# A change to a kernel

A Trainium2 kernel in raw Bass. Each change is traced through the code before it is run; then its result is given, and at the end why.

## The inputs

The reference program's inputs, by name, type and shape:

~~~text
x: float32 [2, 512, 128]
ctx_1024: float32 [2, 77, 128]
L0_attn_w_q: float32 [128, 64]
L0_attn_w_k: float32 [128, 64]
L0_attn_w_v1: float32 [128, 64]
L0_attn_w_v2: float32 [64, 128]
L0_xattn_Wq: float32 [128, 128]
L0_xattn_bq: float32 [128]
L0_xattn_Wk: float32 [128, 128]
L0_xattn_bk: float32 [128]
L0_xattn_Wv: float32 [128, 128]
L0_xattn_bv: float32 [128]
L0_xattn_Wp: float32 [128, 128]
L0_xattn_bp: float32 [128]
L0_ffn_rw1: float32 [128, 128]
L0_ffn_rb1: float32 [128]
L0_ffn_rw2: float32 [128, 8]
L0_ffn_rb2: float32 [8]
L0_ffn_ew1: float32 [8, 128, 256]
L0_ffn_eb1: float32 [8, 256]
L0_ffn_ew2: float32 [8, 256, 128]
L0_ffn_eb2: float32 [8, 128]
~~~

## The kernel

This version passes the check below.

~~~python
import concourse.bass as bass
from concourse import mybir
B, S, D = 2, 512, 128
P = 128
NT = S // P
KD = 64
TC = 77
NH, HD = 16, 8
HG = 4
NG = NH // HG
GR = HG * HD
REPS = 3
QR = REPS * GR
MR = 2 * HG
GK = HG * TC
NC = 3
CR = -(-GK // NC)
CROWS = [min(CR, GK - c * CR) for c in range(NC)]
NE, FH, TOPK = 8, 256, 2
FC = FH // P
NU = NE * FC
EPS = 1e-5
MASKED = -3.0e38
S1_ORDER = """S00 S01 M00 P10 M01 T00 S02 S10 M02 M10 A00 T01 S03 R00 M03 S11 M11 A01 R01 T02 T10 A02 R02 S12
 M12 T03 A10 R10 A03 R03 N00 N01 T11 S13 M13 A11 R11 N02 T12 X01 A12 Q00 R12 T13 Q01 A13 R13 Q02 Q03 L00 N10
 L01 N11 N12 X11"""
GROUP_ORDER = "00 01 02 03 10 11 12 13"
MORE_QUERIES = {1: [(1, 0)], 2: [(1, 1), (1, 2)], 3: [(1, 3)]}
PARTS2 = dict(a=["attend2:0"], b=["attend2:1"], c=["attend2:2", "den_copy"], d=["attend2:3"], e=["attend2:4"],
              f=["attend2:5", "num_copy"], T=["den_T", "den_inverse"], K=["den_back", "y_scale"],
              P=["project", "residual2"], N=["norm3:0", "norm3:1"], M=["norm3:2"],
              Z=["t_T:2", "t_copy:2", "t_lo"], R=["router", "router_tanh", "router_gate"],
              G=["logits", "top2:0", "tanh"], H=["top2:1"], W=["weights_T", "weights_copy", "weights_split"],
              x=["hidden:0", "silu:0"], y=["hidden:1", "silu:1"], z=["hidden:2", "silu:2"])
TAIL_FILL = {5: "a0 b0 c0 d0 e0 f0 T0", 6: "K0 P0 N0", 7: "M0", 8: "a1 Z0 b1 R0 c1 x0 G0 d1 H0 y0 e1 z0 f1 W0"}
NS = 3
C_ID, C_CAUSAL, C_HMASK, C_VMASK, C_IOTA = 0, 128, 256, 260, 272
C_PICK = 280
C_END = 288
X_WQ, X_WK, X_WV, X_WP = 0, 384, 768, 896
X_BQ, X_BV, X_BP, X_END = 1024, 1028, 1156, 1284
F_RW1, F_RW2, F_RB1, F_EB1, F_RB2, F_END = 0, 128, 136, 137, 153, 161
def schedule():
    out = []
    def add(b, *steps):
        for step in steps:
            name, _, i = step.partition(":")
            out.append((name, b, int(i or 0)))
    def tile1(k, b, n, what):
        steps = {"S": ("scores1",), "M": ("rowmax1", "exp1"), "T": ("probs_T", "probs_copy"),
                 "A": ("attend1",), "R": ("rowinv", "residual1", "stats1")}[what]
        add(b, *(f"{s}:{n}" for s in steps))
    units = [(int(u[0]), int(u[1])) for u in GROUP_ORDER.split()]
    def unit(k, name, i=0, per=1):
        if 0 <= k < len(units):
            b, j = units[k]
            out.append((name, b, per * j + i))
    def queries(b, j):
        add(b, f"query:{j}", f"query_hi:{j}", f"query_lo:{j}")
    def slot(k, *more):
        def scores(i):
            unit(k + 1, "scores2", i, NT)
            unit(k + 1, "rowmax2", i, NT)
        def probs(c):
            unit(k - 1, "keyscores2", c, NC)
            unit(k - 1, "exp2", c, NC)
        probs(0)
        scores(0)
        probs(1)
        scores(1)
        unit(k, "maxima_T")
        unit(k, "maxima_row")
        for at in more:
            queries(*at)
        scores(2)
        probs(2)
        scores(3)
        unit(k + 1, "max_split")
    add(0, "norm1:0", "norm1:1", "context_T", "context_copy", "keys", "keys_hi", "values")
    add(1, "norm1:1")
    add(0, "x_T:0", "x_copy:0", "keys_lo", "value_rows")
    add(1, "keys", "keys_hi", "keys_lo")
    add(0, "project1", "g_copy", "val_copy")
    for what in S1_ORDER.split():
        kind, b, n = what[0], int(what[1]), int(what[2])
        if kind == "P":
            add(b, "x_T:0", "x_copy:0", "values", "value_rows", "project1", "g_copy", "val_copy")
        elif kind == "N":
            add(b, f"norm2:{n}")
        elif kind == "X":
            add(b, "x_T:1", "x_copy:1")
        elif kind == "Q":
            queries(b, n)
        elif kind == "L":
            slot(n - 1)
        else:
            tile1(0, b, n, kind)
    for k in range(1, len(units) + 1):
        slot(k, *MORE_QUERIES.get(k, ()))
        for step in TAIL_FILL.get(k, "").split():
            add(int(step[-1]), *PARTS2[step[:-1]])
    def finish2(b):
        yield ["den_T", "den_inverse"]
        yield ["den_back", "y_scale"]
        yield ["project", "residual2"]
        for part in range(3):
            yield [f"norm3:{part}"]
        for part in "Z R x G H y z W".split():
            yield PARTS2[part]
    def experts(b):
        yield ["weight_row:0", "scale:0"]
        for u in range(NU):
            step = []
            if u + 1 < NU:
                if (u + 1) % FC == 0:
                    step.append(f"weight_row:{(u + 1) // FC}")
                step.append(f"scale:{u + 1}")
            if 3 <= u + 2 < NU:
                step += [f"hidden:{u + 2}", f"silu:{u + 2}"]
            step.append(f"expert:{u}")
            yield step
        yield ["y_copy", "finish", "add_rows"]
    first = list(experts(0))
    second = list(finish2(1)) + list(experts(1))
    for n in range(max(len(first), len(second))):
        for b, steps in ((0, first), (1, second)):
            if n < len(steps):
                add(b, *steps[n])
    return out
def uses(steps, kinds):
    count, use = [0] * B, {}
    for step, b, i in steps:
        if step in kinds:
            use[step, b, i] = count[b]
            count[b] += 1
    return use
def decoder_block(nc, x, ctx, consts, self_w, cross_w, bk_row, ffn_w, eb2, ew1, ew2, out):
    f32, f32r, bf16, u32, i32 = (mybir.dt.float32, mybir.dt.float32r, mybir.dt.bfloat16,
                                 mybir.dt.uint32, mybir.dt.int32)
    ALU, ACT, AX = mybir.AluOpType, mybir.ActivationFunctionType, mybir.AxisListType
    def sb(name, shape, dt=f32):
        return nc.alloc_sbuf_tensor(name, shape, dt)
    def sb2(name, shape, dt=f32):
        return [sb(f"{name}{b}", shape, dt) for b in range(B)]
    def sem(name):
        return nc.alloc_semaphore(name)
    def sem2(name):
        return [sem(f"{name}{b}") for b in range(B)]
    def r(ap):
        return ap.bitcast(f32r)
    x_sb = sb2("x_sb", [P, NT, D])
    cst = sb("cst", [P, C_END])
    ident = cst[:, C_ID:C_ID + P]
    ident_b = sb("ident_b", [P, P], bf16)
    causal_b = sb("causal_b", [P, P], bf16)
    selfw = sb("selfw", [KD, 4 * P])
    crossw = sb("crossw", [P, X_END])
    bkrow = sb("bkrow", [1, NG * QR + TC])
    ffnw = sb("ffnw", [P, F_END])
    eb2_sb = sb("eb2_sb", [NE, D])
    ctx_sb = sb("ctx_sb", [TC, B, D])
    w1_sb = sb("w1_sb", [P, NE, FH])
    w2_sb = sb("w2_sb", [P, NE, FC, D])
    w1_hi = sb("w1_hi", [P, NE, FH])
    w1_lo = sb("w1_lo", [P, NE, FH])
    stats = sb("stats", [P, 3, B, NT, 6])
    meanvar = sb("meanvar", [P, 3, B, NT, 2])
    ln_var = sb("ln_var", [P, 3, B, NT])
    ln_half = sb("ln_half", [P, 3, B, NT], i32)
    ln_root = sb("ln_root", [P, 3, 4, B, NT], i32)
    ln_tmp = sb("ln_tmp", [P, 3, 6, B, NT])
    xn = sb2("xn", [P, NT, D])
    a_sb = sb("a_sb", [P, P])
    w12 = sb("w12", [P, P])
    xT = sb2("xT", [P, S])
    gT = sb2("gT", [P, S])
    val = sb2("val", [P, NT, D])
    negmax = sb("negmax", [P, B, NT])
    rowsum = sb("rowsum", [P, B, NT])
    rowinv_sb = sb("rowinv", [P, B, NT])
    prob = [[sb(f"prob{b}_{i}", [P, (i + 1) * P]) for i in range(NT)] for b in range(B)]
    probT = [[sb(f"probT{b}_{i}", [P, (i + 1) * P]) for i in range(NT)] for b in range(B)]
    x1 = sb2("x1", [P, NT, D])
    x1b = sb2("x1b", [P, NT, D])
    ctxT = sb("ctxT", [P, B, HG, TC])
    k_split = sb2("k_split", [QR + MR, NG, TC])
    k_diag = sb2("k_diag", [QR + MR, NG, GK])
    v_rows = sb2("v_rows", [CR, NC, D])
    v_diag = sb2("v_diag", [CR, NC, D])
    ones_diag = sb("ones_diag", [CR, NC, GR])
    q_split = [[sb(f"q_split{b}_{j}", [QR + MR, S]) for j in range(NG)] for b in range(B)]
    max2 = sb("max2", [P, B, NG, NT, HG])
    max2_split = sb("max2_split", [P, B, NG, NT, MR])
    prob2 = [[sb(f"prob2_{b}_{n}", [P, S]) for n in range(NG * NC)] for b in range(B)]
    den_inv = sb("den_inv", [P, B, NT, NH])
    den_sb = [prob[b][NT - 1] for b in range(B)]
    num_sb = [probT[b][NT - 1] for b in range(B)]
    den_inv8, yT = val, gT
    x2 = x1b
    res = x_sb
    tT_hi = sb2("tT_hi", [P, S])
    tT_lo = sb2("tT_lo", [P, S])
    logits = sb("logits", [P, B, NT, NE])
    top8 = sb("top8", [P, B, NT, 8])
    top8_at = sb("top8_at", [P, B, NT, 8], u32)
    top_at = sb("top_at", [P, B, NT, TOPK])
    gap = sb("gap", [P, B, NT])
    gap_tanh = sb("gap_tanh", [P, B, NT])
    w_top = sb("w_top", [P, B, TOPK, NT])
    w_hot = sb("w_hot", [P, B, TOPK, NT, NE])
    w_part = sb("w_part", [P, B, TOPK, NT, NE])
    w_all = sb("w_all", [P, B, NT, NE])
    wT_split = sb2("wT_split", [32 + NE, S])
    pick = sb("pick", [32 + NE, NE])
    tT = [prob2[b][0] for b in range(B)]
    routT = [prob2[b][1] for b in range(B)]
    y_sb = [prob2[b][2] for b in range(B)]
    hid = [prob2[b][3:3 + NS] for b in range(B)]
    hidw = [prob2[b][3 + NS:3 + 2 * NS] for b in range(B)]
    wT = [prob2[b][3 + 2 * NS] for b in range(B)]
    out_sb = x1
    router_z, router_th = y_sb, [prob2[b][4 + 2 * NS] for b in range(B)]
    bank = [[nc.alloc_psum_tensor(f"bank{b}_{n}", [P, 512], f32) for n in range(4)] for b in range(B)]
    T, U, V, W = ([bank[b][n] for b in range(B)] for n in range(4))
    d_const, d_self, d_ctx, d_cross, d_bk, d_ffn, d_eb2, d_ew1, d_ew2, d_out = (
        sem(n) for n in ("d_const", "d_self", "d_ctx", "d_cross", "d_bk", "d_ffn", "d_eb2", "d_ew1",
                         "d_ew2", "d_out"))
    d_x = sem2("d_x")
    dve_step, pool_step, mask_ready, aw_mm, aw_ready, ctxT_mm, ctxT_ready, ones_ready, pick_ready, w1_ready = (
        sem(n) for n in ("dve_step", "pool_step", "mask_ready", "aw_mm", "aw_ready", "ctxT_mm",
                         "ctxT_ready", "ones_ready", "pick_ready", "w1_ready"))
    norm_ready, norm_T_mm, norm_T_ready = (sem2(n) for n in ("norm_ready", "norm_T_mm", "norm_T_ready"))
    g_mm, g_ready, v_mm, v_ready = (sem2(n) for n in ("g_mm", "g_ready", "v_mm", "v_ready"))
    k_mm, k_hi, k_lo, k_ready = (sem2(n) for n in ("k_mm", "k_hi", "k_lo", "k_ready"))
    v2_mm, v2_rows, v2_ready = (sem2(n) for n in ("v2_mm", "v2_rows", "v2_ready"))
    s_mm, s_max, p_ready = (sem2(n) for n in ("s_mm", "s_max", "p_ready"))
    pT_mm, pT_ready, o_mm, x1_ready, x1b_ready = (
        sem2(n) for n in ("pT_mm", "pT_ready", "o_mm", "x1_ready", "x1b_ready"))
    inv_ready, stat_ready, aggr_ready = (sem2(n) for n in ("inv_ready", "stat_ready", "aggr_ready"))
    q_mm, q_hi, vw_read = (sem2(n) for n in ("q_mm", "q_hi", "vw_read"))
    s2_mm, m_split, tu_mm, tu_read = (sem2(n) for n in ("s2_mm", "m_split", "tu_mm", "tu_read"))
    den_mm, num_mm, den_ready, num_ready, dT_mm, dinv_ready, rT_mm, yT_ready, wp_mm, x2_ready = (
        sem2(n) for n in ("den_mm", "num_mm", "den_ready", "num_ready", "dT_mm", "dinv_ready", "rT_mm", "yT_ready",
                          "wp_mm", "x2_ready"))
    res_ready, tT_hi_ready, tT_lo_ready, rout_tanh, rout_z, hid_mm, rout_ready, lg_mm, lg_ready, gap_ready, tanh_ready = (
        sem2(n) for n in ("res_ready", "tT_hi_ready", "tT_lo_ready", "rout_tanh", "rout_z", "hid_mm", "rout_ready", "lg_mm",
                          "lg_ready", "gap_ready", "tanh_ready"))
    w_ready, wT_mm, wT_full, wT_hi, wT_lo = (
        sem2(n) for n in ("w_ready", "wT_mm", "wT_full", "wT_hi", "wT_lo"))
    wb_mm, z_mm, silu_ready, hidw_ready, e_mm, y_ready, yo_mm, out_ready = (
        sem2(n) for n in ("wb_mm", "z_mm", "silu_ready", "hidw_ready", "e_mm", "y_ready", "yo_mm",
                          "out_ready"))
    SCHEDULE = schedule()
    vw_use = uses(SCHEDULE, ("query", "scores2"))
    tu_use = {at: n + 1 for at, n in uses(SCHEDULE, ("maxima_T", "keyscores2")).items()}
    x_rows = x.rearrange("b (t p) d -> p b t d", p=P)
    out_rows = out.rearrange("b (t p) d -> p b t d", p=P)
    with nc.Block() as block:
        @block.sync
        def _(sp):
            sp.dma_start(x_sb[0][:, :, :], x_rows[:, 0]).then_inc(d_x[0], 16)
            sp.dma_start(cst[:, :], consts).then_inc(d_const, 16)
            sp.dma_start(x_sb[1][:, :, :], x_rows[:, 1]).then_inc(d_x[1], 16)
            sp.dma_start(bkrow[:, :], bk_row).then_inc(d_bk, 16)
            sp.dma_start(w1_sb[:, :, :], ew1.rearrange("e d h -> d e h")).then_inc(d_ew1, 16)
            sp.dma_start(ffnw[:, :], ffn_w).then_inc(d_ffn, 16)
            sp.dma_start(eb2_sb[:, :], eb2).then_inc(d_eb2, 16)
            for b in range(B):
                sp.wait_ge(out_ready[b], 1)
                sp.dma_start(out_rows[:, b], out_sb[b][:, :, :]).then_inc(d_out, 16)
            sp.wait_ge(d_out, 16 * B)
        @block.gpsimd
        def _(pool):
            g = nc.gpsimd
            steps = [0]
            def link(ins):
                steps[0] += 1
                ins.then_inc(pool_step, 1)
                pool.wait_ge(pool_step, steps[0])
            for b in range(B):
                link(g.memset(k_split[b][QR:QR + MR, :, :], 1.0))
            for b in range(B):
                link(g.memset(wT_split[b][:, :], 0.0))
            pool.wait_ge(d_const, 16)
            g.tensor_copy(ident_b[:, :], ident).then_inc(mask_ready, 1)
            g.tensor_copy(causal_b[:, :], cst[:, C_CAUSAL:C_CAUSAL + P]).then_inc(mask_ready, 1)
            vmask = cst[0:CR, C_VMASK:C_VMASK + NC * HG]
            g.tensor_copy(ones_diag[:, :, :].rearrange("p c (h d) -> p (c h) d", d=HD),
                          vmask.unsqueeze(2).broadcast_to([CR, NC * HG, HD])).then_inc(ones_ready, 1)
            hmask = cst[0:QR + MR, C_HMASK:C_HMASK + HG]
            for b in range(B):
                pool.wait_ge(k_lo[b], 1)
                for j in range(NG):
                    g.tensor_tensor(
                        r(k_diag[b][:, j, :]).rearrange("p (h t) -> p h t", h=HG),
                        k_split[b][:, j, :].unsqueeze(1).broadcast_to([QR + MR, HG, TC]),
                        hmask.unsqueeze(2).broadcast_to([QR + MR, HG, TC]), ALU.mult).then_inc(k_ready[b], 1)
            for b in range(B):
                for c in range(NC):
                    k = CROWS[c]
                    pool.wait_ge(v2_rows[b], c + 1)
                    g.tensor_tensor(
                        v_diag[b][0:k, c, :].rearrange("p (j h d) -> p j h d", j=NG, h=HG),
                        v_rows[b][0:k, c, :].rearrange("p (j h d) -> p j h d", j=NG, h=HG),
                        vmask[0:k, c * HG:(c + 1) * HG].unsqueeze(1).unsqueeze(3)
                        .broadcast_to([k, NG, HG, HD]), ALU.mult).then_inc(v2_ready[b], 1)
            g.tensor_copy(r(pick[:, :]), cst[0:32 + NE, C_PICK:C_PICK + NE]).then_inc(pick_ready, 1)
            pool.wait_ge(d_ew1, 16)
            for e in range(NE):
                link(g.tensor_copy(r(w1_hi[:, e, :]), w1_sb[:, e, :]))
                g.tensor_tensor(r(w1_lo[:, e, :]), w1_sb[:, e, :], w1_hi[:, e, :],
                                ALU.subtract).then_inc(w1_ready, 1)
                if e % 4 == 3:
                    b = e // 4
                    pool.wait_ge(x1_ready[b], NT)
                    g.tensor_tensor(x1b[b][:, :, :], x1[b][:, :, :],
                                    crossw[:, X_BP:X_BP + D].unsqueeze(1).broadcast_to([P, NT, D]),
                                    ALU.add).then_inc(x1b_ready[b], 1)
            for b in range(B):
                pool.wait_ge(norm_ready[b], 3 * NT)
                g.tensor_tensor(res[b][:, :, :], x2[b][:, :, :], xn[b][:, :, :], ALU.add).then_inc(res_ready[b], 1)
        @block.scalar
        def _(act):
            a = nc.scalar
            act.dma_start(selfw[:, :], self_w).then_inc(d_self, 16)
            act.dma_start(ctx_sb[:, :, :], ctx.rearrange("b t d -> t b d")).then_inc(d_ctx, 16)
            act.dma_start(crossw[:, :], cross_w).then_inc(d_cross, 16)
            act.dma_start(w2_sb[:, :, :, :], ew2.rearrange("e (c h) d -> h e c d", h=P)).then_inc(d_ew2, 16)
            act.wait_ge(aw_mm, 1)
            a.activation(a_sb[:, :], T[1][:, 0:P], ACT.Copy, scale=float(KD) ** -0.5).then_inc(aw_ready, 1)
            a.activation(w12[:, :], T[1][:, P:2 * P], ACT.Copy).then_inc(aw_ready, 1)
            def x_copy(b, stage):
                act.wait_ge(norm_T_mm[b], stage + 1)
                a.activation(xT[b][:, :], T[b][:, :], ACT.Copy).then_inc(norm_T_ready[b], 1)
            def context_copy(b, _):
                act.wait_ge(ctxT_mm, 1)
                for n in range(B):
                    a.activation(ctxT[:, n, :, :], W[0][:, n * TC:(n + 1) * TC].unsqueeze(1)
                                 .broadcast_to([P, HG, TC]), ACT.Copy).then_inc(ctxT_ready, 1)
            def g_copy(b, _):
                act.wait_ge(g_mm[b], 1)
                a.activation(gT[b][:, :], T[b][:, :], ACT.Copy).then_inc(g_ready[b], 1)
            def keys_hi(b, _):
                act.wait_ge(k_mm[b], 1)
                a.activation(r(k_split[b][0:QR, :, :]),
                             W[b][0:QR, 0:GK].rearrange("p (j t) -> p j t", j=NG), ACT.Copy).then_inc(k_hi[b], 1)
            def exp1(b, n):
                i = NT - 1 - n
                act.wait_ge(s_max[b], n + 1)
                a.activation(prob[b][i][:, :], (V, U)[n % 2][b][:, 0:(i + 1) * P], ACT.Exp,
                             bias=negmax[:, b, i:i + 1], accum_out=rowsum[:, b, i:i + 1]).then_inc(p_ready[b], 1)
            def probs_copy(b, n):
                i = NT - 1 - n
                act.wait_ge(pT_mm[b], n + 1)
                a.activation(probT[b][i][:, :], W[b][:, 0:(i + 1) * P], ACT.Copy).then_inc(pT_ready[b], 1)
            def query_hi(b, j):
                act.wait_ge(q_mm[b], j + 1)
                a.activation(r(q_split[b][j][0:QR, :]), (V, W)[vw_use["query", b, j] % 2][b][0:QR, :],
                             ACT.Identity, bias=crossw[0:QR, X_BQ + j:X_BQ + j + 1]).then_inc(q_hi[b], 1)
            def maxima_row(b, j):
                n = tu_use["maxima_T", b, j]
                act.wait_ge(tu_mm[b], n)
                a.activation(r(q_split[b][j][QR:QR + MR, :]), (T, U)[n % 2][b][0:MR, :],
                             ACT.Copy).then_inc(tu_read[b], 1)
            def exp2(b, at):
                n, c = tu_use["keyscores2", b, at], at % NC
                act.wait_ge(tu_mm[b], n)
                a.activation(prob2[b][at][0:CROWS[c], :], (T, U)[n % 2][b][0:CROWS[c], :],
                             ACT.Exp, scale=float(HD) ** -0.5).then_inc(tu_read[b], 1)
            def den_copy(b, _):
                act.wait_ge(den_mm[b], 1)
                a.activation(den_sb[b][:, :], W[b][:, :], ACT.Copy).then_inc(den_ready[b], 1)
            def num_copy(b, _):
                act.wait_ge(num_mm[b], 1)
                a.activation(num_sb[b][:, :], V[b][:, :], ACT.Copy).then_inc(num_ready[b], 1)
            def t_copy(b, stage):
                act.wait_ge(norm_T_mm[b], stage + 1)
                a.activation(tT[b][:, :], T[b][:, :], ACT.Copy).then_inc(norm_T_ready[b], 1)
                a.activation(r(tT_hi[b][:, :]), T[b][:, :], ACT.Copy).then_inc(tT_hi_ready[b], 1)
            def router_tanh(b, _):
                act.wait_ge(d_ffn, 16)
                act.wait_ge(hid_mm[b], 1)
                a.activation(router_z[b][:, :], U[b][:, :], ACT.Identity,
                             bias=ffnw[:, F_RB1:F_RB1 + 1]).then_inc(rout_z[b], 1)
                act.wait_ge(rout_z[b], 1)
                a.activation(router_th[b][:, :], router_z[b][:, :], ACT.Tanh,
                             scale=0.5).then_inc(rout_tanh[b], 1)
            def tanh(b, _):
                act.wait_ge(gap_ready[b], 1)
                a.activation(gap_tanh[:, b, :], gap[:, b, :], ACT.Tanh, scale=0.5).then_inc(tanh_ready[b], 1)
            def weights_copy(b, _):
                act.wait_ge(wT_mm[b], 1)
                a.activation(wT[b][0:NE, :], V[b][0:NE, :], ACT.Copy).then_inc(wT_full[b], 1)
            def silu(b, u):
                act.wait_ge(z_mm[b], u + 1)
                if u >= NS:
                    act.wait_ge(hidw_ready[b], u - NS + 1)
                a.activation(hid[b][u % NS][:, :], (T, U)[u % 2][b][:, :], ACT.Silu,
                             bias=ffnw[:, F_EB1 + u:F_EB1 + u + 1]).then_inc(silu_ready[b], 1)
            def y_copy(b, _):
                act.wait_ge(e_mm[b], NU)
                a.activation(y_sb[b][:, :], W[b][:, :], ACT.Copy).then_inc(y_ready[b], 1)
            parts = dict(x_copy=x_copy, context_copy=context_copy, g_copy=g_copy, keys_hi=keys_hi, exp1=exp1,
                         probs_copy=probs_copy, query_hi=query_hi, maxima_row=maxima_row, exp2=exp2,
                         den_copy=den_copy, num_copy=num_copy, t_copy=t_copy, router_tanh=router_tanh,
                         tanh=tanh, weights_copy=weights_copy, silu=silu, y_copy=y_copy)
            for step, b, i in SCHEDULE:
                if step in parts:
                    parts[step](b, i)
        @block.vector
        def _(dve):
            v = nc.vector
            steps = [0]
            def mark(ins):
                steps[0] += 1
                ins.then_inc(dve_step, 1)
            def link(ins):
                mark(ins)
                dve.wait_ge(dve_step, steps[0])
            def row_stats(stage, b, t, src):
                v.bn_stats(stats[:, stage, b, t, :], src[:, t, :]).then_inc(stat_ready[b], 1)
            def reciprocal_root(stage, b, part):
                var, half, root = ln_var[:, stage, b], ln_half[:, stage, b], ln_root[:, stage, :, b]
                if part == 0:
                    link(v.tensor_scalar(var, meanvar[:, stage, b, :, 1], EPS, None, ALU.add))
                    link(v.tensor_scalar(half, var.bitcast(i32), 1, None, ALU.arith_shift_right))
                    link(v.tensor_scalar(root[:, 0], half, -1.0, float(0x5f3759df), ALU.mult, ALU.add))
                for k in ((0,), (1, 2))[part]:
                    y0, y1 = root[:, k].bitcast(f32), root[:, k + 1].bitcast(f32)
                    h0, h1 = ln_tmp[:, stage, 2 * k, b], ln_tmp[:, stage, 2 * k + 1, b]
                    link(v.scalar_tensor_tensor(h0, y0, -0.5, y0, ALU.mult, ALU.mult))
                    link(v.tensor_tensor(h1, h0, var, ALU.mult))
                    link(v.scalar_tensor_tensor(y1, h1, 1.5, y0, ALU.add, ALU.mult))
            def row_aggregates(stage, b):
                dve.wait_ge(stat_ready[b], NT * (stage + 1))
                for t in range(NT):
                    v.bn_aggr(meanvar[:, stage, b, t, :], stats[:, stage, b, t, :]).then_inc(aggr_ready[b], 1)
                dve.wait_ge(aggr_ready[b], NT * (stage + 1))
            def normalise(stage, b, src):
                if stage > 0:
                    dve.wait_ge(norm_T_mm[b], stage)
                for t in range(NT):
                    v.tensor_scalar(xn[b][:, t, :], src[:, t, :], meanvar[:, stage, b, t, 0:1],
                                    ln_root[:, stage, 3, b, t:t + 1].bitcast(f32), ALU.subtract,
                                    ALU.mult).then_inc(norm_ready[b], 1)
            def norm1(b, part):
                if part == 0:
                    for n in range(B):
                        dve.wait_ge(d_x[n], 16)
                        for t in range(NT):
                            row_stats(0, n, t, x_sb[n])
                    for n in range(B):
                        row_aggregates(0, n)
                    for k in range(2):
                        reciprocal_root(0, slice(0, B), k)
                else:
                    normalise(0, b, x_sb[b])
            def norm2(b, part):
                if part == 0:
                    row_aggregates(1, b)
                if part < 2:
                    reciprocal_root(1, b, part)
                else:
                    normalise(1, b, x1[b])
            def norm3(b, part):
                if part == 0:
                    dve.wait_ge(x2_ready[b], 1)
                    for t in range(NT):
                        row_stats(2, b, t, x2[b])
                    row_aggregates(2, b)
                if part < 2:
                    reciprocal_root(2, b, part)
                else:
                    normalise(2, b, x2[b])
            def val_copy(b, _):
                dve.wait_ge(v_mm[b], 1)
                v.tensor_copy(val[b][:, :, :], U[b][:, :].rearrange("p (t d) -> p t d", d=D)
                              ).then_inc(v_ready[b], 1)
            def keys_lo(b, _):
                dve.wait_ge(k_hi[b], 1)
                v.tensor_tensor(r(k_split[b][2 * GR:QR, :, :]),
                                W[b][2 * GR:QR, 0:GK].rearrange("p (j t) -> p j t", j=NG),
                                k_split[b][2 * GR:QR, :, :], ALU.subtract).then_inc(k_lo[b], 1)
            def value_rows(b, _):
                dve.wait_ge(d_cross, 16)
                dve.wait_ge(v2_mm[b], 1)
                for c in range(NC):
                    k = CROWS[c]
                    v.tensor_tensor(v_rows[b][0:k, c, :], V[b][0:k, c * D:(c + 1) * D],
                                    crossw[0:k, X_BV:X_BV + D], ALU.add).then_inc(v2_rows[b], 1)
            def rowmax1(b, n):
                i = NT - 1 - n
                dve.wait_ge(s_mm[b], n + 1)
                v.tensor_reduce(negmax[:, b, i:i + 1], (V, U)[n % 2][b][:, 0:(i + 1) * P], AX.X, ALU.max,
                                negate=True).then_inc(s_max[b], 1)
            def rowinv(b, n):
                i = NT - 1 - n
                dve.wait_ge(p_ready[b], n + 1)
                v.reciprocal(rowinv_sb[:, b, i:i + 1], rowsum[:, b, i:i + 1]).then_inc(inv_ready[b], 1)
            def residual1(b, n):
                i = NT - 1 - n
                dve.wait_ge(inv_ready[b], n + 1)
                dve.wait_ge(o_mm[b], n + 1)
                v.scalar_tensor_tensor(x1[b][:, i, :], T[b][:, i * P:(i + 1) * P],
                                       rowinv_sb[:, b, i:i + 1], x_sb[b][:, i, :], ALU.mult,
                                       ALU.add).then_inc(x1_ready[b], 1)
            def stats1(b, n):
                dve.wait_ge(x1_ready[b], n + 1)
                row_stats(1, b, NT - 1 - n, x1[b])
            def query_lo(b, j):
                dve.wait_ge(q_hi[b], j + 1)
                v.scalar_tensor_tensor(r(q_split[b][j][GR:2 * GR, :]),
                                       (V, W)[vw_use["query", b, j] % 2][b][GR:2 * GR, :],
                                       crossw[GR:2 * GR, X_BQ + j:X_BQ + j + 1],
                                       q_split[b][j][GR:2 * GR, :], ALU.add, ALU.subtract
                                       ).then_inc(vw_read[b], 1)
            def rowmax2(b, at):
                n, j, i = vw_use["scores2", b, at], at // NT, at % NT
                dve.wait_ge(s2_mm[b], at + 1)
                v.tensor_reduce(max2[:, b, j, i, :],
                                (V, W)[n % 2][b][:, 0:GK].rearrange("p (h t) -> p h t", h=HG), AX.X,
                                ALU.max, negate=True).then_inc(vw_read[b], 1)
            def max_split(b, j):
                dve.wait_ge(vw_read[b], vw_use["scores2", b, NT * j + NT - 1] + 1)
                hi, lo = max2_split[:, b, j, :, 0:HG], max2_split[:, b, j, :, HG:MR]
                link(v.tensor_copy(r(hi), max2[:, b, j, :, :]))
                v.tensor_tensor(r(lo), max2[:, b, j, :, :], hi, ALU.subtract).then_inc(m_split[b], 1)
            def den_inverse(b, _):
                dve.wait_ge(dT_mm[b], 1)
                link(v.reciprocal(den_inv[:, b, :, :],
                                  W[b][:, :].rearrange("p (t h d) -> p t h d", t=NT, d=HD)[:, :, :, 0]))
                v.tensor_copy(den_inv8[b][:, :, :].rearrange("p t (h d) -> p t h d", d=HD),
                              den_inv[:, b, :, :].unsqueeze(3).broadcast_to([P, NT, NH, HD])
                              ).then_inc(dinv_ready[b], 1)
            def y_scale(b, _):
                dve.wait_ge(rT_mm[b], 1)
                dve.wait_ge(num_ready[b], 1)
                v.tensor_tensor(yT[b][:, :], num_sb[b][:, :], W[b][:, :], ALU.mult).then_inc(yT_ready[b], 1)
            def residual2(b, _):
                dve.wait_ge(wp_mm[b], 1)
                dve.wait_ge(x1b_ready[b], 1)
                v.tensor_tensor(x2[b][:, :, :], x1b[b][:, :, :],
                                V[b][:, :].rearrange("p (t d) -> p t d", d=D), ALU.add).then_inc(x2_ready[b], 1)
            def t_lo(b, _):
                dve.wait_ge(tT_hi_ready[b], 1)
                v.tensor_tensor(r(tT_lo[b][:, :]), T[b][:, :], tT_hi[b][:, :],
                                ALU.subtract).then_inc(tT_lo_ready[b], 1)
            def router_gate(b, _):
                dve.wait_ge(rout_tanh[b], 1)
                dve.wait_ge(rout_z[b], 1)
                v.scalar_tensor_tensor(routT[b][:, :], router_th[b][:, :], 1.0, router_z[b][:, :], ALU.add,
                                       ALU.mult).then_inc(rout_ready[b], 1)
            def top2(b, part):
                lg = logits[:, b]
                if part == 0:
                    dve.wait_ge(d_ffn, 16)
                    dve.wait_ge(lg_mm[b], 1)
                    link(v.scalar_tensor_tensor(
                        lg, V[b][:, 0:NT * NE].rearrange("p (t e) -> p t e", e=NE), 0.5,
                        ffnw[:, F_RB2:F_RB2 + NE].unsqueeze(1).broadcast_to([P, NT, NE]), ALU.mult, ALU.add))
                    for t in range(NT):
                        mark(v.max(top8[:, b, t, :], lg[:, t, :]))
                    dve.wait_ge(dve_step, steps[0])
                    v.tensor_tensor(gap[:, b, :], top8[:, b, :, 1], top8[:, b, :, 0],
                                    ALU.subtract).then_inc(gap_ready[b], 1)
                    for t in range(NT):
                        mark(v.max_index(top8_at[:, b, t, :], top8[:, b, t, :], lg[:, t, :]))
                    dve.wait_ge(dve_step, steps[0])
                    mark(v.tensor_copy(top_at[:, b, :, :], top8_at[:, b, :, 0:TOPK]))
                    return
                dve.wait_ge(dve_step, steps[0])
                for k in range(TOPK):
                    mark(v.tensor_tensor(w_hot[:, b, k], cst[:, C_IOTA:C_IOTA + NE].unsqueeze(1)
                                         .broadcast_to([P, NT, NE]),
                                         top_at[:, b, :, k].unsqueeze(2).broadcast_to([P, NT, NE]),
                                         ALU.is_equal))
                dve.wait_ge(tanh_ready[b], 1)
                for k in range(TOPK):
                    mark(v.tensor_scalar(w_top[:, b, k, :], gap_tanh[:, b, :], (-0.5, 0.5)[k], 0.5,
                                         ALU.mult, ALU.add))
                dve.wait_ge(dve_step, steps[0])
                for k in range(TOPK):
                    mark(v.tensor_tensor(w_part[:, b, k], w_hot[:, b, k],
                                         w_top[:, b, k, :].unsqueeze(2).broadcast_to([P, NT, NE]), ALU.mult))
                dve.wait_ge(dve_step, steps[0])
                v.tensor_tensor(w_all[:, b], w_part[:, b, 0], w_part[:, b, 1], ALU.add).then_inc(w_ready[b], 1)
            def weights_split(b, _):
                dve.wait_ge(wT_full[b], 1)
                v.tensor_copy(r(wT_split[b][0:NE, :]), V[b][0:NE, :]).then_inc(wT_hi[b], 1)
                dve.wait_ge(wT_hi[b], 1)
                v.tensor_tensor(r(wT_split[b][32:32 + NE, :]), V[b][0:NE, :], wT_split[b][0:NE, :],
                                ALU.subtract).then_inc(wT_lo[b], 1)
            def scale(b, u):
                dve.wait_ge(silu_ready[b], u + 1)
                dve.wait_ge(wb_mm[b], u // FC + 1)
                if u >= NS:
                    dve.wait_ge(e_mm[b], u - NS + 1)
                v.tensor_tensor(hidw[b][u % NS][:, :], hid[b][u % NS][:, :], V[b][:, :],
                                ALU.mult).then_inc(hidw_ready[b], 1)
            def add_rows(b, _):
                dve.wait_ge(yo_mm[b], 1)
                dve.wait_ge(res_ready[b], 1)
                v.tensor_tensor(out_sb[b][:, :, :], res[b][:, :, :],
                                T[b][:, :].rearrange("p (t d) -> p t d", d=D), ALU.add).then_inc(out_ready[b], 1)
            parts = dict(norm1=norm1, norm2=norm2, norm3=norm3, val_copy=val_copy, keys_lo=keys_lo,
                         value_rows=value_rows, rowmax1=rowmax1, rowinv=rowinv, residual1=residual1,
                         stats1=stats1, query_lo=query_lo, rowmax2=rowmax2, max_split=max_split,
                         den_inverse=den_inverse, y_scale=y_scale, residual2=residual2, t_lo=t_lo, router_gate=router_gate,
                         top2=top2, weights_split=weights_split, scale=scale, add_rows=add_rows)
            for step, b, i in SCHEDULE:
                if step in parts:
                    parts[step](b, i)
        @block.tensor
        def _(pe):
            mm, tr = nc.tensor.matmul, nc.tensor.transpose
            def cols(i):
                return slice(i * P, (i + 1) * P)
            pe.wait_ge(d_self, 16)
            mm(T[1][:, 0:P], selfw[:, 0:P], selfw[:, P:2 * P], start=True, stop=True)
            mm(T[1][:, P:2 * P], selfw[:, 2 * P:3 * P], selfw[:, 3 * P:4 * P], start=True,
               stop=True).then_inc(aw_mm, 1)
            pe.wait_ge(d_const, 16)
            def x_T(b, stage):
                if stage == 0 and b == 1:
                    pe.wait_ge(aw_ready, 2)
                if stage == 1:
                    pe.wait_ge(x1_ready[b], NT)
                for t in range(NT):
                    pe.wait_ge(norm_ready[b], NT * stage + t + 1)
                    last = tr(T[b][:, cols(t)], xn[b][:, t, :], ident)
                last.then_inc(norm_T_mm[b], 1)
            def context_T(b, _):
                pe.wait_ge(d_ctx, 16)
                for n in range(B):
                    last = tr(W[0][:, n * TC:(n + 1) * TC], ctx_sb[:, n, :], ident[0:TC, 0:TC])
                last.then_inc(ctxT_mm, 1)
            def project1(b, _):
                pe.wait_ge(aw_ready, 2)
                pe.wait_ge(norm_T_ready[b], 1)
                mm(T[b][:, :], a_sb[:, :], xT[b][:, :], start=True, stop=True).then_inc(g_mm[b], 1)
                for t in range(NT):
                    last = mm(U[b][:, cols(t)], xT[b][:, cols(t)], w12[:, :], start=True, stop=True)
                last.then_inc(v_mm[b], 1)
            def keys(b, _):
                pe.wait_ge(d_cross, 16)
                pe.wait_ge(d_bk, 16)
                pe.wait_ge(ctxT_ready, B)
                for j in range(NG):
                    k_out = W[b][0:QR, j * TC:(j + 1) * TC]
                    mm(k_out, crossw[:, X_WK + j * QR:X_WK + (j + 1) * QR], ctxT[:, b, 0, :], start=True,
                       stop=False)
                    last = mm(k_out, bkrow[0:1, j * QR:(j + 1) * QR], bkrow[0:1, NG * QR:NG * QR + TC],
                              start=False, stop=True)
                last.then_inc(k_mm[b], 1)
            def values(b, _):
                flat = ctxT[:, b, :, :].rearrange("p h t -> p (h t)")
                for c in range(NC):
                    last = mm(V[b][0:CROWS[c], cols(c)], flat[:, c * CR:c * CR + CROWS[c]],
                              crossw[:, X_WV:X_WV + D], start=True, stop=True)
                last.then_inc(v2_mm[b], 1)
            def scores1(b, n):
                i = NT - 1 - n
                if n == 0:
                    pe.wait_ge(mask_ready, 2)
                    pe.wait_ge(g_ready[b], 1)
                    pe.wait_ge(v2_rows[b], NC)
                elif n == 1:
                    pe.wait_ge(v_ready[b], 1)
                else:
                    pe.wait_ge(p_ready[b], n - 1)
                sc = (V, U)[n % 2][b]
                mm(sc[:, 0:(i + 1) * P], gT[b][:, cols(i)], xT[b][:, 0:(i + 1) * P], start=True, stop=False)
                mm(sc[:, cols(i)], ident_b[:, :], causal_b[:, :], start=False, stop=True).then_inc(s_mm[b], 1)
            def probs_T(b, n):
                i = NT - 1 - n
                pe.wait_ge(p_ready[b], n + 1)
                if n > 0:
                    pe.wait_ge(pT_ready[b], n)
                else:
                    pe.wait_ge(k_lo[b], 1)
                for k in range(i + 1):
                    last = tr(W[b][:, cols(k)], prob[b][i][:, cols(k)], ident)
                last.then_inc(pT_mm[b], 1)
            def attend1(b, n):
                i = NT - 1 - n
                if n == 0:
                    pe.wait_ge(g_ready[b], 1)
                else:
                    pe.wait_ge(x1_ready[b], n)
                pe.wait_ge(pT_ready[b], n + 1)
                for k in range(i + 1):
                    last = mm(T[b][:, cols(i)], probT[b][i][:, cols(k)], val[b][:, k, :],
                              start=(k == 0), stop=(k == i))
                last.then_inc(o_mm[b], 1)
            def query(b, j):
                n = vw_use["query", b, j]
                if n >= 2:
                    pe.wait_ge(vw_read[b], n - 1)
                elif n == 0:
                    pe.wait_ge(p_ready[b], NT)
                    pe.wait_ge(norm_T_ready[b], 2)
                else:
                    pe.wait_ge(pT_ready[b], NT)
                mm((V, W)[n % 2][b][0:QR, :], crossw[:, X_WQ + j * QR:X_WQ + (j + 1) * QR], xT[b][:, :],
                   start=True, stop=True).then_inc(q_mm[b], 1)
            def scores2(b, at):
                n, j, i = vw_use["scores2", b, at], at // NT, at % NT
                pe.wait_ge(vw_read[b], vw_use["query", b, j] + 1)
                pe.wait_ge(vw_read[b], n - 1)
                pe.wait_ge(k_ready[b], j + 1)
                mm((V, W)[n % 2][b][:, 0:GK], r(q_split[b][j][0:QR, cols(i)]), r(k_diag[b][0:QR, j, :]),
                   start=True, stop=True).then_inc(s2_mm[b], 1)
            def maxima_T(b, j):
                n = tu_use["maxima_T", b, j]
                pe.wait_ge(m_split[b], j + 1)
                if n >= 3:
                    pe.wait_ge(tu_read[b], n - 2)
                for i in range(NT):
                    last = tr((T, U)[n % 2][b][0:MR, cols(i)], max2_split[:, b, j, i, :], ident)
                last.then_inc(tu_mm[b], 1)
            def keyscores2(b, at):
                n, j, c = tu_use["keyscores2", b, at], at // NC, at % NC
                if n >= 3:
                    pe.wait_ge(tu_read[b], n - 2)
                pe.wait_ge(tu_read[b], tu_use["maxima_T", b, j])
                mm((T, U)[n % 2][b][0:CROWS[c], :], r(k_diag[b][:, j, c * CR:c * CR + CROWS[c]]),
                   r(q_split[b][j][:, :]), start=True, stop=True).then_inc(tu_mm[b], 1)
            def attend2(b, part):
                c, dst = part % NC, (W, V)[part // NC]
                if part == 0:
                    pe.wait_ge(ones_ready, 1)
                    pe.wait_ge(vw_read[b], NG + NG * NT)
                    pe.wait_ge(tu_read[b], NG + NG * NC)
                if part == NC:
                    pe.wait_ge(v2_ready[b], NC)
                k = CROWS[c]
                for j in range(NG):
                    lhsT = v_diag[b][0:k, c, j * GR:(j + 1) * GR] if dst is V else ones_diag[0:k, c, :]
                    last = mm(dst[b][j * GR:(j + 1) * GR, :], lhsT, prob2[b][j * NC + c][0:k, :],
                              start=(c == 0), stop=(c == NC - 1), tile_position=(0, j * GR))
                if c == NC - 1:
                    last.then_inc((den_mm, num_mm)[part // NC][b], 1)
            def den_T(b, _):
                pe.wait_ge(den_ready[b], 1)
                for i in range(NT):
                    last = tr(W[b][:, cols(i)], den_sb[b][:, cols(i)], ident)
                last.then_inc(dT_mm[b], 1)
            def den_back(b, _):
                pe.wait_ge(dinv_ready[b], 1)
                for i in range(NT):
                    last = tr(W[b][:, cols(i)], den_inv8[b][:, i, :], ident)
                last.then_inc(rT_mm[b], 1)
            def project(b, _):
                pe.wait_ge(yT_ready[b], 1)
                for i in range(NT):
                    last = mm(V[b][:, cols(i)], yT[b][:, cols(i)], crossw[:, X_WP:X_WP + D], start=True,
                              stop=True)
                last.then_inc(wp_mm[b], 1)
            def router(b, _):
                pe.wait_ge(d_ffn, 16)
                pe.wait_ge(norm_T_ready[b], 3)
                mm(U[b][:, :], ffnw[:, F_RW1:F_RW1 + P], tT[b][:, :], start=True, stop=True).then_inc(hid_mm[b], 1)
            def logits_(b, _):
                pe.wait_ge(rout_ready[b], 1)
                pe.wait_ge(x2_ready[b], 1)
                for t in range(NT):
                    last = mm(V[b][:, t * NE:(t + 1) * NE], routT[b][:, cols(t)], ffnw[:, F_RW2:F_RW2 + NE],
                              start=True, stop=True)
                last.then_inc(lg_mm[b], 1)
            def weights_T(b, _):
                pe.wait_ge(w_ready[b], 1)
                for t in range(NT):
                    last = tr(V[b][0:NE, cols(t)], w_all[:, b, t, :], ident)
                last.then_inc(wT_mm[b], 1)
            def hidden(b, u):
                e, c = u // FC, u % FC
                h = slice(c * P, (c + 1) * P)
                if u == 0:
                    pe.wait_ge(tT_lo_ready[b], 1)
                elif u == 1:
                    pe.wait_ge(rout_z[b], 1)
                else:
                    pe.wait_ge(silu_ready[b], u - 1)
                pe.wait_ge(w1_ready, e + 1)
                z = (T, U)[u % 2][b][:, :]
                mm(z, r(w1_hi[:, e, h]), r(tT_hi[b][:, :]), start=True, stop=False)
                mm(z, r(w1_lo[:, e, h]), r(tT_hi[b][:, :]), start=False, stop=False)
                mm(z, r(w1_hi[:, e, h]), r(tT_lo[b][:, :]), start=False, stop=True).then_inc(z_mm[b], 1)
            def weight_row(b, e):
                if e == 0:
                    pe.wait_ge(pick_ready, 1)
                    pe.wait_ge(wT_lo[b], 1)
                    pe.wait_ge(d_eb2, 16)
                    mm(W[b][:, :], eb2_sb[:, :], wT[b][0:NE, :], start=True, stop=False)
                else:
                    pe.wait_ge(hidw_ready[b], FC * e)
                mm(V[b][:, :], r(pick[:, e:e + 1]).broadcast_to([32 + NE, P]), r(wT_split[b][:, :]), start=True,
                   stop=True).then_inc(wb_mm[b], 1)
            def expert(b, u):
                e, c = u // FC, u % FC
                pe.wait_ge(d_ew2, 16)
                pe.wait_ge(hidw_ready[b], u + 1)
                mm(W[b][:, :], w2_sb[:, e, c, :], hidw[b][u % NS][:, :], start=False,
                   stop=(u == NU - 1)).then_inc(e_mm[b], 1)
            def finish(b, _):
                pe.wait_ge(y_ready[b], 1)
                for i in range(NT):
                    last = tr(T[b][:, cols(i)], y_sb[b][:, cols(i)], ident)
                last.then_inc(yo_mm[b], 1)
            parts = dict(x_T=x_T, t_T=x_T, context_T=context_T, project1=project1, keys=keys,
                         values=values, scores1=scores1, probs_T=probs_T, attend1=attend1, query=query,
                         scores2=scores2, maxima_T=maxima_T, keyscores2=keyscores2, attend2=attend2,
                         den_T=den_T, den_back=den_back, project=project, router=router, logits=logits_,
                         weights_T=weights_T, hidden=hidden, weight_row=weight_row, expert=expert,
                         finish=finish)
            for step, b, i in SCHEDULE:
                if step in parts:
                    parts[step](b, i)
def kernel(**inputs):
    import numpy as np
    import concourse.bacc as bacc
    from concourse.bass_utils import run_bass_kernel_spmd
    a = {k: np.ascontiguousarray(v) for k, v in inputs.items()}
    row = np.arange(P)
    causal = np.where(row[None, :] > row[:, None], MASKED, 0.0)
    hrow = np.where(row < QR, (row % GR) // HD, (row - QR) % HG)
    hmask = hrow[:, None] == np.arange(HG)[None, :]
    pair = np.arange(NC)[None, :] * CR + row[:, None]
    vmask = ((pair // TC)[:, :, None] == np.arange(HG)[None, None, :]).reshape(P, NC * HG)
    iota = np.tile(np.arange(NE)[None, :], (P, 1))
    pick = (row % 32)[:, None] == np.arange(NE)[None, :]
    consts = np.concatenate([np.eye(P), causal, hmask, vmask, iota, pick], 1).astype(np.float32)
    def rep(w):
        parts = [w[..., j * GR:(j + 1) * GR] for j in range(NG) for _ in range(REPS)]
        return np.concatenate(parts, -1)
    def across(v):
        return np.tile(v[None, :], (P, 1))
    self_w = np.concatenate([a["L0_attn_w_q"].T, a["L0_attn_w_k"].T, a["L0_attn_w_v1"].T,
                             a["L0_attn_w_v2"]], 1)
    bq = np.concatenate([rep(a["L0_xattn_bq"]).reshape(NG, QR).T, np.zeros((P - QR, NG), np.float32)], 0)
    cross_w = np.concatenate([rep(a["L0_xattn_Wq"].T), rep(a["L0_xattn_Wk"].T), a["L0_xattn_Wv"].T,
                              a["L0_xattn_Wp"].T, bq, across(a["L0_xattn_bv"]), across(a["L0_xattn_bp"])], 1)
    bk_row = np.concatenate([rep(a["L0_xattn_bk"]), np.ones(TC, np.float32)])[None, :]
    ffn_w = np.concatenate([a["L0_ffn_rw1"], a["L0_ffn_rw2"], a["L0_ffn_rb1"][:, None],
                            a["L0_ffn_eb1"].reshape(NU, P).T, across(a["L0_ffn_rb2"])], 1)
    arrays = {"x": a["x"], "ctx": a["ctx_1024"], "consts": consts, "self_w": self_w, "cross_w": cross_w,
              "bk_row": bk_row, "ffn_w": ffn_w, "eb2": a["L0_ffn_eb2"], "ew1": a["L0_ffn_ew1"],
              "ew2": a["L0_ffn_ew2"]}
    arrays = {k: np.ascontiguousarray(v) for k, v in arrays.items()}
    nc = bacc.Bacc("TRN2", target_bir_lowering=False, num_devices=1)
    aps = [nc.dram_tensor(f"in_{k}", v.shape, mybir.dt.float32, kind="ExternalInput").ap()
           for k, v in arrays.items()]
    out = nc.dram_tensor("out", (B, S, D), mybir.dt.float32, kind="ExternalOutput").ap()
    decoder_block(nc, *aps, out)
    result = run_bass_kernel_spmd(nc, [{f"in_{k}": v for k, v in arrays.items()}], core_ids=[0])
    return result.results[0]["out"]
~~~

## The check

Each version is built for the chip and then run in the instruction-level simulator with its race detector on. The run must end, and the outputs must be finite and agree with the reference within bounds. A version can fail by a data race, a semaphore race, a deadlock, NaN or inf, wrong values, a read of memory that it has not written, or a refusal by the build. The simulator fills memory that was never written with NaN and refuses most reads of bytes that still belong to an earlier tile.

## Change 1, to the kernel above

~~~diff
--- before.py
+++ after.py
@@ -25,7 +25,7 @@
  M12 T03 A10 R10 A03 R03 N00 N01 T11 S13 M13 A11 R11 N02 T12 X01 A12 Q00 R12 T13 Q01 A13 R13 Q02 Q03 L00 N10
  L01 N11 N12 X11"""
 GROUP_ORDER = "00 01 02 03 10 11 12 13"
-MORE_QUERIES = {1: [(1, 0)], 2: [(1, 1), (1, 2)], 3: [(1, 3)]}
+MORE_QUERIES = {1: [(1, 0), (1, 1)], 2: [(1, 2)], 3: [(1, 3)]}
 PARTS2 = dict(a=["attend2:0"], b=["attend2:1"], c=["attend2:2", "den_copy"], d=["attend2:3"], e=["attend2:4"],
               f=["attend2:5", "num_copy"], T=["den_T", "den_inverse"], K=["den_back", "y_scale"],
               P=["project", "residual2"], N=["norm3:0", "norm3:1"], M=["norm3:2"],
@@ -70,12 +70,14 @@
         scores(1)
         unit(k, "maxima_T")
         unit(k, "maxima_row")
-        for at in more:
-            queries(*at)
+        for b, j in more:
+            add(b, f"query:{j}")
         scores(2)
         probs(2)
         scores(3)
         unit(k + 1, "max_split")
+        for b, j in more:
+            add(b, f"query_hi:{j}", f"query_lo:{j}")
     add(0, "norm1:0", "norm1:1", "context_T", "context_copy", "keys", "keys_hi", "values")
     add(1, "norm1:1")
     add(0, "x_T:0", "x_copy:0", "keys_lo", "value_rows")
~~~

### Trace

1. The diff, hunk by hunk.
 - `MORE_QUERIES` moves query (1,1) from slot 2 to slot 1; slot 2 keeps (1,2) and slot 3 keeps (1,3).
 - In `slot`, `query:{j}` stays between `maxima_row` and `scores(2)`. `query_hi` and `query_lo` move behind `scores(3)` and `max_split`. Touched: banks V and W of b=1, `q_mm`, `q_hi`, `vw_read`, `vw_use`, `q_split`.

2. Do the use numbers change? `vw_use` counts `query` and `scores2` per batch. For b=1, slots 1 and 2 give q0=0, q1=1, q2=2, since scores there belong to units (0,2) and (0,3). Slot 3 has `k + 1` = 4, unit (1,0): s0=3, s1=4, q3=5, s2=6, s3=7. The numbers equal the old ones; even uses are in V, odd in W.

3. First trip, slot 1. q0 waits `p_ready[1]` 4 and `norm_T_ready[1]` 2; q1 waits `pT_ready[1]` 4. They fill V and W. At the slot's end come `query_hi:0`, `query_lo:0`, `query_hi:1`, `query_lo:1`, so `vw_read[1]` goes to 2. The `max_split` ahead of them is (0,2), which waits on `vw_read[0]`; batch 0's queries all came earlier through `queries`. Nothing sticks here.

4. Middle trip, slot 2. q2 is use 2 and waits `vw_read[b], n - 1` = 1, so V has been read by `query_lo:0`. Afterwards `query_lo:2` raises `vw_read[1]` to 3. The move of (1,1) is sound in itself.

5. Slot 3 on VectorE, b=1: rowmax2 s0 (count 4), s1 (5), s2 (6), s3 (7), `max_split` (1,0), and only then `query_lo:3`. The order of reads is now 0,1,2,3,4,6,7,5, while the waits treat the count as if reads came in use order.

6. Does q3's bank survive until it is read? q3 (use 5) waits 4 and writes `W[1][0:96, :]`. s2 (use 6) waits 5, reached after rowmax2 s1; V is free. s3 (use 7) waits `n - 1` = 6. Formerly the sixth increment was `query_lo:3` or later; now rowmax2 s2 supplies it. So s3 writes `W[1][:, 0:308]` while q3's result is still wanted there.

7. Does another line order s3 against `query_hi:3`? `query_hi` waits only `q_mm[1]` 4, met by q3. Before it ScalarE does `exp2` of unit (0,2), c=2, which waits on a keyscores2 matmul issued before s3. The waits of s3 are `vw_read[1]` 1 and 6 and `k_ready[1]` 1; none reflects `q_hi[1]` 4. So a TensorE write and a ScalarE read of the same bytes in W[1] are unordered, whichever runs first. The Trainium skill's PSUM page says engines do not order themselves, and that two of them on one bank and quadrant at once is a collision.

8. Is rowmax2 s3 also involved? VectorE reads W[1] for s3 after `s2_mm[1]` 4, while ScalarE may read W[1] in `query_hi:3`; that is a second unordered pair on the bank. Had `query_lo:3` been reached, it would have subtracted from s3's scores rather than the query.

9. Is `max_split` (1,0) satisfiable? It waits `vw_use["scores2", 1, 3] + 1` = 8. Step 5 gives 7 increments before it. The eighth is `query_lo:3`, behind it on the same VectorE stream; the only other sources, rowmax2 of later scores, are behind it too. VectorE therefore stops for ever at this wait. The run could not end in any schedule.

10. Which is met earlier? q3, s3 and `query_hi:3` need nothing from the blocked VectorE wait: s3 needs count 6, reached before it, and ScalarE needs `q_mm` and `tu_mm[0]`. Its slot-3 `maxima_row` and `exp2` work belongs to units (0,3) and (0,2), whose `max_split` lies in earlier slots. So both racing accesses execute before the machine runs dry, and a detector working by order sees them on every schedule. The stall is noticed only once no engine can move.

11. Weighing: two faults, both sure from the printed lines. The race on W[1] between scores2:3 and `query_hi:3` is met first in time; the VectorE self-wait at `max_split` follows. The forecast is a data race, with a deadlock as the close alternative if the stall is reported ahead of it.

Verdict before the run: it fails with a data race (chance of passing: 2 in 100).

### Result

The version failed with a data race.

~~~text
PsumBankConflict: PSUM bank conflict (core 0): PE WRITE(bank1_3) and the earlier Activation READ(bank1_3) both use PSUM bank 7, partitions 0-31, and nothing orders them: the earlier instruction is Activation instruction #53 and engine PE is only synchronized with Activation instructions through #50.
Prior Instruction I-235 : ACT Activation wait:S[q_mm1]>=4 out=[dt.float32r@q_split1_3_set:[[512, 96], [1, 512]]] in=[dt.float32@bank1_3_set:[[512, 96], [1, 512]], dt.float32@crossw_set+1027:[[1284, 96], [1, 1]], 1, 0] func=ActivationFunctionType.Identity  update:S[q_hi1]++1
Current Instruction I-1360 :  PE Matmult wait:S[k_ready1]>=1 out=[dt.float32@bank1_3_set:[[512, 128], [1, 308]]] in=[dt.float32r@k_diag1_set:[[1232, 96], [1, 308]], dt.float32r@q_split1_0_set+384:[[512, 96], [1, 128]]] start_tensor_calc=True stop_tensor_calc=True tile_size=(128, 128) tile_position=(0, 0)  update:S[s2_mm1]++1
~~~

## Trying a fix

Steps 6 and 7 found this fault: bank1_3 is W[1], PE I-1360 is s3 of unit (1,0), and ACT I-235, waiting q_mm1 at 4, is `query_hi:3`. PE is synchronized only through Activation #50; the read is #53. Step 9's self-wait shares the misplaced slot-3 query.

~~~diff
--- before.py
+++ after.py
@@ -26,5 +26,5 @@
  L01 N11 N12 X11"""
 GROUP_ORDER = "00 01 02 03 10 11 12 13"
-MORE_QUERIES = {1: [(1, 0), (1, 1)], 2: [(1, 2)], 3: [(1, 3)]}
+MORE_QUERIES = {1: [(1, 0), (1, 1)], 2: [(1, 2), (1, 3)]}
 PARTS2 = dict(a=["attend2:0"], b=["attend2:1"], c=["attend2:2", "den_copy"], d=["attend2:3"], e=["attend2:4"],
               f=["attend2:5", "num_copy"], T=["den_T", "den_inverse"], K=["den_back", "y_scale"],
~~~

Batch 1 queries become uses 0 to 3, all read by the end of slot 2, before unit (1,0) takes uses 4 to 7. Reads follow use order again: s0 waits 3, s1 waits 4, and `max_split` finds its 8. New q3 waits 2, supplied at slot 1's end. The total stays 20 and each query has its own `q_split`. The remaining risk is an ordering missed with two queries open together; it looks small. Chance of passing: 94 in 100.

The patched version passed the check.

The pass confirms that placing query 3 in slot 2 removes both the reported race and any stall at `max_split`; the patched version was not run on a chip. The patch cures the fault through the order of uses and adds no wait. Both parts of the change stay, but slot 3 no longer carries a query, so query 3 no longer runs among batch 1's first scores.

## Why change 1 failed

`vw_read[b]` is a bare count, and `pe.wait_ge(vw_read[b], n - 1)` is enough by itself only if VectorE's first `n - 1` reads include that of use `n - 2`, the last use of the same bank. The rule comes from the code. Before the change `queries` put `query_lo:3` ahead of `rowmax2` of scores 2, so the sixth increment was its own. After the change the sixth comes from `rowmax2` of scores 2, and scores 3 can write W[1] before `query_hi:3` has read it.

A run on a chip could go wrong: the Trainium skill's PSUM page reports an error and wrong data when such accesses overlap, and an early write would replace the query (not run).

The trace in hindsight. The forecast was right. Steps 6 and 7 decided it and hold. The result settles the race and that the checker meets it before any stall. Step 9's stall was not seen in a run, but the code bears it out: seven increments stand before a `max_split` that waits for 8. The patched version lacks it, since four `query_lo` and four `rowmax2` come first. Step 8's second pair is not reported either; the same reordering removes it.

To carry over. When the reads behind a bank-rotation semaphore are moved, list the increments in the reader's issue order and check that each wait's count still includes the read of the bank it reuses, above all where both kinds of use belong to one batch.
